# A change to a kernel

A Trainium2 kernel in raw Bass. Each change is traced through the code before it is run; then its result is given, and at the end why.

## The inputs

From the reference program:

~~~python
kernel_name = 'mk_lm_tower_d1_tok_ids1024_r4_292143'
~~~

The reference program's inputs, by name, type and shape:

~~~text
x: int32 [16, 512]
L0_tok_emb0: float32 [5000, 256]
L0_tok_emb1: float32 [5000, 64]
L0_tok_emb2: float32 [40000, 16]
L0_tok_emb3: float32 [217735, 4]
L0_tok_proj0: float32 [256, 256]
L0_tok_proj1: float32 [256, 64]
L0_tok_proj2: float32 [256, 16]
L0_tok_proj3: float32 [256, 4]
L0_attn_nu_log: float32 [256]
L0_attn_theta_log: float32 [256]
L0_attn_B_re: float32 [256, 256]
L0_attn_B_im: float32 [256, 256]
L0_attn_C_re: float32 [256, 256]
L0_attn_C_im: float32 [256, 256]
L0_attn_D_skip: float32 [256]
L0_ffn_clip_x: float32 [1]
L0_ffn_clip_down: float32 [1]
L0_ffn_w_gate: float32 [704, 256]
L0_ffn_w_up: float32 [704, 256]
L0_ffn_w_down: float32 [256, 704]
~~~

## The kernel

This version passes the check below. Parts that the changes do not touch are left out, as marked.

~~~python
from contextlib import ExitStack
import concourse.bass as bass
from concourse import mybir
F32 = mybir.dt.float32
F16 = mybir.dt.float16
BF16 = mybir.dt.bfloat16
I32 = mybir.dt.int32
ALU = mybir.AluOpType
ACT = mybir.ActivationFunctionType
AX = mybir.AxisListType
ALLMAX = bass.bass_isa.ReduceOp.max
P = 128
EPS = 1e-5
QMAX = 127.0
CUTS = (0, 5000, 10000, 50000, 267735)
ROUND = 12582912.0
B_SCALE = 16.0
TAU = 8
LOG2E = 1.4426950408889634
LN2_HI, LN2_LO = 0.693359375, -2.12194440054690583e-4
TWO_PI_HI, TWO_PI_LO = 6.28125, 1.9353071795864769e-3
EXP_C = (1 / 5040, 1 / 720, 1 / 120, 1 / 24, 1 / 6, 0.5, 1.0)
SIN_C = (1 / 362880, -1 / 5040, 1 / 120, -1 / 6)
COS_C = (-1 / 3628800, 1 / 40320, -1 / 720, 1 / 24, -0.5)
def first(n):
    return isinstance(n, int) and n == 0
def lm_tower(nc, x, tables, first_unit, proj, nu_log, theta_log, B_re, B_im, C_re, C_im, D_skip,
             clip_x, clip_down, w_gate, w_up, w_down, out, spill):
    NSEQ, T = x.shape
    D, NH, FF = proj[0].shape[0], nu_log.shape[0], w_gate.shape[0]
    NG, J = NSEQ // 4, T // TAU
# ... lines 32 to 36 left out
    NU = NS // 4
    HU = 11 * 512
    assert J == 64 and D == 256 and NH == 256 and sum(WID) == 340 and FF == 5 * P + 64
    with ExitStack() as ctx:
        def sb(name, shape, dt=F32):
            return ctx.enter_context(nc.sbuf_tensor(name, shape, dt))
        arena = sb("arena", [P, 52736])
        def at(start, n, dt=F32):
            v = arena[:, start:start + n]
            return v if dt == F32 else v.bitcast(dt)
        WORK = NU * HU
        Hid = at(0, WORK).rearrange("p (u c t) -> p u c t", c=11, t=512)
        Res = at(WORK - NT * D, NT * D).rearrange("p (n q d) -> p n q d", q=2, d=D)
        Bhi = at(0, 4096, F16).rearrange("p (t k m) -> p t k m", k=2, m=512)
        Blo = at(4096, 4096, F16).rearrange("p (t k m) -> p t k m", k=2, m=512)
        Ct = at(8192, 8192).rearrange("p (t c r d) -> p t c r d", c=2, r=2, d=D)
        Loc = at(16384, 9216).rearrange("p (c t w) -> p c t w", c=2, w=512)
# ... lines 54 to 61 stand in the diff
        EmbT = at(WORK + 768, 768).rearrange("p (q k) -> p q k", q=2)
        Hin = at(WORK + 1536, 512).rearrange("p (q d) -> p q d", q=2)
        Xn = at(WORK + 2048, 512).rearrange("p (q d) -> p q d", q=2)
        Xhi = at(WORK + 2560, 256, F16).rearrange("p (k t) -> p k t", k=2)
        Xlo = at(WORK + 2816, 256, F16).rearrange("p (k t) -> p k t", k=2)
        PT = at(WORK + 3072, 768).rearrange("p (k d) -> p k d", k=3)
        Full = at(WORK + 3840, 1024).rearrange("p (c w) -> p c w", c=2)
        R1 = at(WORK + 4864, 512).rearrange("p (r b j) -> p r b j", r=2, b=4)
        R2 = at(WORK + 5376, 512).rearrange("p (r b j) -> p r b j", r=2, b=4)
        A8 = at(WORK + 5888, 512).rearrange("p (c w) -> p c w", c=2)
        Drow = at(WORK + 6400, 256)
        LATE = WORK + 6656
        Mask = at(LATE, 256).rearrange("p (i n) -> p i n", i=4)
        Idx = at(LATE + 256, NT, I32)
        FT = at(LATE + 320, 256).rearrange("p (c r j) -> p c r j", c=2, r=2)
# ... lines 77 to 82 stand in the diff
        Full2 = at(26112, 1024).rearrange("p (c w) -> p c w", c=2)
        Wraw = [at(1536 * i, 1536).rearrange("p (r k) -> p r k", r=FC) for i in range(2)]
        Draw = at(3072, 2 * FF).rearrange("p (m i) -> p m i", m=2)
        Wint = [at(4480 + 768 * i, 768, BF16).rearrange("p (r k) -> p r k", r=FC) for i in range(2)]
        Dint = at(6016, 768, BF16).rearrange("p (m i) -> p m i", m=2)
        WT = [at(WORK + 768 * i, 768, BF16).rearrange("p (k i) -> p k i", k=2) for i in range(2)]
        DT = at(WORK + 1536, 768, BF16).rearrange("p (c h) -> p c h", c=FC)
        Z = at(WORK + 2304, 1024).rearrange("p (i d) -> p i d", d=D)
        Xint = at(WORK + 3328, 512, BF16).rearrange("p (i d) -> p i d", d=D)
        Xq = [at(WORK + 3840 + 512 * e, 512, BF16).rearrange("p (k t) -> p k t", k=2) for e in range(2)]
        Sil = [at(WORK + a, 512) for a in (4864, 5376, 6144)]
        Srow = at(WORK + 5888, 256)
        A2, B2, V2, Y2 = (at(LATE + 64 * i, NT) for i in range(4))
        T2 = at(LATE + 256, 2 * NT).rearrange("p (i n) -> p i n", i=2)
        Hq = [at(a, 2816, BF16).rearrange("p (c t) -> p c t", c=11) for a in (WORK + 2304, 0)]
        Ring = [at(WORK + s, 512).rearrange("p (q d) -> p q d", q=2) for s in (5120, 6144, 6656, 7168)]
        Yt = [at(WORK + 512 * i, 512).rearrange("p (q d) -> p q d", q=2) for i in range(2)]
        assert WORK + 7680 == 52736
        idf = sb("idf", [P, P])
        idb = sb("idb", [P, P], BF16)
        RP = sb("RP", [P, 2, TAU])
        SC = sb("SC", [P, 48])
        TMP = at(WORK + 3840, 128)
        LN = at(LATE + 576, 32)
# ... lines 107 to 112 stand in the diff
        SIGX, SIGH = cols(16), cols(17)
        SX, INVX, SH, INVH = cols(18), cols(19), cols(20), cols(21)
        C1, S1, GAM = cols(22, 2), cols(24, 2), cols(26, 2)
        SWD, INVD = cols(28, 2), cols(30, 2)
        EPSC = cols(32)
# ... lines 118 to 121 left out
        psH = ctx.enter_context(nc.psum_tensor("psH", [P, 2, D], F32))
        psX = ctx.enter_context(nc.psum_tensor("psX", [P, 2, 256], F32))
        psB = ctx.enter_context(nc.psum_tensor("psB", [P, 2, 512], F32))
        psC = ctx.enter_context(nc.psum_tensor("psC", [P, 2, 512], F32))
        GateP = [psE[:, 0, :], psE[:, 1, :], psC[:, 0, :]]
        UpP = [psB[:, 0, :], psB[:, 1, :], psC[:, 1, :]]
# ... lines 128 to 137 stand in the diff
            "amax amax_all x_scale zq zclip x_int xqT_ps xq gu_ps silu hidden "
            "hmax hmax_all h_scale ones_ready diag_ready srow_ps "
            "hz hclip hq y_ps y_sb y_added").split()}
        gathered = [ctx.enter_context(nc.semaphore(f"gathered{i}")) for i in range(3)]
# ... lines 142 to 145 left out
        def _(sp):
            xv = x.rearrange("(g b) (j t) -> b j g t", b=2, t=TAU)
            for b in range(2):
                sp.dma_start(Ids[64 * b:64 * b + 64, :].rearrange("p (g t) -> p g t", t=TAU),
                             xv[b]).then_inc(s["ids_in"], 16)
            with nc.allow_non_contiguous_dma(reason="a few hundred scalars, once"):
                sp.dma_start(ARG[:, 0:2], nu_log.rearrange("(c p) -> p c", p=P)).then_inc(s["args_in"], 16)
                sp.dma_start(ARG[:, 2:4], theta_log.rearrange("(c p) -> p c", p=P)).then_inc(s["args_in"], 16)
            for i, c in ((4, clip_x), (5, clip_down)):
                sp.dma_start(ARG[:, i:i + 1], c.rearrange("(o n) -> o n", o=1).to_broadcast([P, 1])
                             ).then_inc(s["args_in"], 16)
            k = 0
            for p, w in zip(proj, WID):
# ... lines 159 to 165 stand in the diff
            def spill_steps(first, count):
                with sp.Fori(first, first + count) as n:
                    sp.wait_ge(s["h1_kept"], n + 2)
                    sp.dma_start(spill[:, bass.ds(n, 1), :],
                                 Res[:, bass.ds(n, 1), :, :].rearrange("p n q d -> p n (q d)")
                                 ).then_inc(s["spilled"], 16)
            spill_steps(0, NS - TAU)
            sp.wait_ge(s["u_ps"], 2 * NS)
            for i, w in enumerate((w_gate, w_up)):
                sp.dma_start(Wraw[i][:, 0:5, :], w[0:5 * P, :].rearrange("(r p) k -> p r k", p=P)
                             ).then_inc(s["wraw_in"], 16)
                for e in range(2):
                    sp.dma_start(Wraw[i][64 * e:64 * e + 64, 5, :], w[5 * P:FF, :]).then_inc(s["wraw_in"], 16)
            sp.dma_start(Draw, w_down.rearrange("(m p) i -> p m i", p=P)).then_inc(s["wraw_in"], 16)
            spill_steps(NS - TAU, TAU)
            sp.wait_ge(s["spilled"], 16 * NS)
            sp.wait_ge(s["h_scale"], 1)
            outv = out.rearrange("(g q b) t d -> g q (b t) d", q=2, b=2).rearrange("g q (p t) d -> g t p q d", t=TAU)
            def load(n, i):
                sp.dma_start(Ring[i].rearrange("p (o q) d -> p o (q d)", o=1), spill[:, bass.ds(n, 1), :]
# ... lines 186 to 188 left out
            def store_steps(g, last):
                for t in range(TAU):
                    i = t % 4
                    sp.wait_ge(s["y_added"], g * TAU + (t + 1))
                    sp.dma_start(outv[g, t], Ring[i]
# ... lines 194 to 197 left out
                    if t == 0 and not isinstance(g, int):
                        sp.wait_ge(stored[j], g * 32)
                    elif t or g:
                        sp.wait_ge(stored[j], g * 32 + 16 * ((t + 3) // 4))
                    load(g * TAU + (t + 3), j)
            store_steps(0, False)
            with sp.Fori(1, NG - 1) as g:
                store_steps(g, False)
            store_steps(NG - 1, True)
            for i in range(4):
                sp.wait_ge(stored[i], 16 * NS // 4)
        @block.gpsimd
        def _(pool):
            pool.memset(idf[:, :], 0.0).then_inc(s["ident"], 1)
            pool.wait_ge(s["ident"], 1)
            pool.affine_select(out=idf[:, :], in_=idf[:, :], compare_op=ALU.not_equal, fill=1.0, base=0,
                               pattern=[[-1, P]], channel_multiplier=1).then_inc(s["ident"], 1)
            pool.wait_ge(s["ident"], 2)
            pool.tensor_copy(idb[:, :], idf[:, :]).then_inc(s["ident"], 1)
            pool.memset(EPSC, EPS).then_inc(s["ident"], 1)
# ... lines 218 to 220 left out
            pool.memset(A8, 0.0).then_inc(s["filled"], 1)
            def gather(n):
# ... lines 223 to 225 left out
                for q in range(2):
                    c = (2 * g + q) * TAU + t
                    pool.indirect_dma_start(Gat[:, n % 3, q, :], None, tables,
                                            bass.IndirectOffsetOnAxis(ap=Idx[:, c:c + 1], axis=0)
# ... lines 230 to 242 left out
            def residual(n):
                pool.wait_ge(s["x_ready"], n + 1)
                pool.tensor_tensor(Res[:, n, :, :], Xn,
                                   Drow.rearrange("p (o d) -> p o d", o=1).to_broadcast([P, 2, D]),
                                   ALU.mult).then_inc(s["skip_term"], 1)
                pool.wait_ge(s["skip_term"], n + 1)
                pool.tensor_tensor(Res[:, n, :, :], Res[:, n, :, :], Hin, ALU.add).then_inc(s["res_ready"], 1)
            pool.wait_ge(s["index_ready"], 1)
            for n in range(3):
                gather(n)
# ... lines 253 to 262 stand in the diff
            for n in range(NS):
                residual(n)
                if n + 3 < NS:
                    mask(n + 3)
# ... lines 267 to 272 left out
            with pool.Fori(0, NG) as g:
# ... lines 274 to 279 left out
        def _(act):
            act.wait_ge(s["projT_ps"], 1)
            act.activation(PT[:, 0:2, :], psC[:, 0, :].rearrange("p (k d) -> p k d", k=2), ACT.Copy
                           ).then_inc(s["projT_sb"], 1)
            act.activation(TMP[:, 44:45], idf[:, 0:1], ACT.Copy).then_inc(s["h1_kept"], 1)
            act.activation(PT[0:KE - 256, 2, :], psC[0:KE - 256, 1, 0:D], ACT.Copy).then_inc(s["projT_sb"], 1)
            act.wait_ge(s["gamma_sq"], 1)
            act.activation(TMP[:, 0:2], GAM, ACT.Sqrt).then_inc(s["gamma_rt"], 1)
            def embT(n):
                act.wait_ge(s["emb_ps"], n + 1)
                if not first(n):
                    act.wait_ge(s["h_ps"], n)
                act.activation(EmbT, psE[:, :, 0:384], ACT.Copy).then_inc(s["emb_sb"], 1)
            def statistics(n):
                act.wait_ge(s["h_ps"], n + 1)
                if not first(n):
                    act.wait_ge(s["res_ready"], n)
                for q in range(2):
                    last = act.activation(Hin[:, q, :], psH[:, q, :], ACT.Copy, accum_out=LN[:, q:q + 1])
                last.then_inc(s["h_sb"], 1)
                act.wait_ge(s["h_sb"], n + 1)
                act.activation(LN[:, 2:4], LN[:, 0:2], ACT.Copy, scale=-1 / D).then_inc(s["mean1"], 1)
                act.wait_ge(s["mean1"], n + 1)
                if not first(n):
# ... lines 304 to 309 left out
                act.activation(LN[:, 6:8], LN[:, 4:6], ACT.Sqrt, scale=1 / D, bias=EPSC).then_inc(s["sd_ready"], 1)
            def normed(n):
                act.wait_ge(s["ln_ready"], n + 1)
                for q in range(2):
                    last = act.activation(Xn[:, q, :], Hin[:, q, :], ACT.Identity, scale=LN[:, 8 + q:9 + q],
                                          bias=LN[:, 10 + q:11 + q])
                last.then_inc(s["x_ready"], 1)
            def x_high(n):
                act.wait_ge(s["xT_ps"], n + 1)
                if not first(n):
                    act.wait_ge(s["u_ps"], 2 * n)
                act.activation(Xhi, psX[:, :, :], ACT.Copy).then_inc(s["x_hi"], 1)
            def put_away(n, src=Hout):
                act.wait_ge(s["h1"], n + 2)
                for q in range(2):
                    last = act.activation(Res[:, n, q, :], src[:, q, :], ACT.Copy, accum_out=LN[:, 12 + q:13 + q])
                last.then_inc(s["sum2"], 1)
                act.wait_ge(s["sum2"], n + 1)
                act.activation(NM2[:, bass.ds(n * 2, 2)], LN[:, 12:14], ACT.Copy, scale=-1 / D)
                act.activation(LN[:, 14:16], LN[:, 12:14], ACT.Copy, scale=-1 / D).then_inc(s["mean2"], 1)
# ... lines 330 to 335 left out
                act.activation(SQ2[:, bass.ds(n * 2, 2)], LN[:, 16:18], ACT.Copy).then_inc(s["stat2"], 1)
            def step(n, keeps):
                statistics(n + 2)
                embT(n + 3)
                normed(n + 2)
# ... lines 341 to 361 stand in the diff
            x_high(0)
# ... lines 363 to 369 stand in the diff
            statistics(NS - 1)
            normed(NS - 1)
            put_away(NS - 4 - TAU)
            x_high(NS - 2)
# ... lines 374 to 380 left out
            for i in range(2):
                for r in range(FC):
                    act.activation(Wraw[i][:, r, :], Wraw[i][:, r, :], ACT.Copy, scale=INVW[:, i, r:r + 1])
                put_away(NS - TAU + 2 + i, (Hout, Hout2)[i])
            for m in range(2):
                last = act.activation(Draw[:, m, :], Draw[:, m, :], ACT.Copy, scale=INVD[:, m:m + 1])
# ... lines 387 to 389 left out
            for i in range(2):
                act.wait_ge(s["w_ps"], i + 1)
                for k in range(2):
                    act.activation(WT[i][:, k, :], WP[i][k][:, 0:768], ACT.Copy).then_inc(s["w_sb"], 1)
                put_away(NS - 2 + i, (Hout, Hout2)[i])
            act.wait_ge(s["w_ps"], 3)
            for k in range(2):
                act.activation(DT[:, 3 * k:3 * k + 3, :].rearrange("p c h -> p (c h)"), WP[0][k][:, 0:3 * D], ACT.Copy
# ... lines 398 to 400 left out
            def normed2(k, i):
                if i == 0 and not first(k):
                    act.wait_ge(s["x_int"], k)
                c = k * 4 + i
                act.activation(Z[:, i, :], Res[:, 2 * k + i // 2, i % 2, :], ACT.Identity,
                               scale=A2[:, bass.ds(c, 1)], bias=B2[:, bass.ds(c, 1)]).then_inc(s["zq"], 1)
            def x_ints(k, e):
                act.wait_ge(s["xqT_ps"], k + 1)
                act.activation(Xq[e], psX[:, :, :].bitcast(BF16), ACT.Copy).then_inc(s["xq"], 1)
            def gates(u, e, more):
                for c in range(FC):
                    k = (u * 2 + e) * FC + c
                    act.wait_ge(s["gu_ps"], k + 1)
                    if not (isinstance(k, int) and k < 3):
# ... lines 415 to 430 left out
            with act.Fori(1, NU - 1) as u:
# ... lines 432 to 436 left out
            with act.Fori(0, NU) as u:
                for a, b in ((10, 11), (0, 5), (5, 10)):
                    act.activation(Hid[:, u, a:b, :], Hid[:, u, a:b, :], ACT.Copy, scale=INVH).then_inc(s["hz"], 1)
        @block.vector
        def _(dve):
            links = [0]
            def link(ins):
                links[0] += 1
                ins.then_inc(s["chain"], 1)
                dve.wait_ge(s["chain"], links[0])
            def ts(*a):
                link(dve.tensor_scalar(*a))
            def tt(*a):
                link(dve.tensor_tensor(*a))
            def stt(*a):
                link(dve.scalar_tensor_tensor(*a))
            def exponential(dst, src, n):
                a, r, q = TMP[:, 0:n], TMP[:, 8:8 + n], TMP[:, 16:16 + n]
                ts(r, src, -87.0, 88.0, ALU.max, ALU.min)
                ts(a, r, LOG2E, ROUND, ALU.mult, ALU.add)
                ts(a, a, -ROUND, None, ALU.add)
                stt(r, a, -LN2_HI, r, ALU.mult, ALU.add)
                stt(r, a, -LN2_LO, r, ALU.mult, ALU.add)
                ts(q, r, EXP_C[0], None, ALU.mult)
                for c in EXP_C[1:]:
                    stt(q, q, c, r, ALU.add, ALU.mult)
# ... lines 463 to 473 stand in the diff
                last = dve.tensor_scalar(Ge[:, i, :], Idf, float(cut), None, ALU.is_ge)
            link(last)
            link(dve.tensor_tensor(Mask, Ge[:, 0:4, :], Ge[:, 1:5, :], ALU.subtract))
            link(dve.memset(Off, 0.0))
            for i, w in enumerate(WID):
                ts(Term, Idf, float(w // 4), float(first_unit[i] - CUTS[i] * (w // 4)), ALU.mult, ALU.add)
                tt(Term, Term, Mask[:, i, :], ALU.mult)
                tt(Off, Off, Term, ALU.add)
            dve.tensor_copy(Idx, Off).then_inc(s["index_ready"], 1)
            dve.wait_ge(s["args_in"], 64)
            ts(ARG[:, 4:6], ARG[:, 4:6], -1.0, None, ALU.mult)
            exponential(E1, ARG, 6)
            ts(E1[:, 4:6], E1[:, 4:6], 1.0, None, ALU.add)
# ... lines 487 to 565 stand in the diff
                def link_ln(ins):
                    base[0] += 1
                    ins.then_inc(s["ln_chain"], 1)
                    dve.wait_ge(s["ln_chain"], n * LNK + base[0])
                y, t, v = LN[:, 18:20], LN[:, 20:22], LN[:, 22:24]
                dve.wait_ge(s["sd_ready"], n + 1)
                dve.tensor_scalar(v, LN[:, 4:6], 1 / D, EPS, ALU.mult, ALU.add)
# ... lines 573 to 580 left out
            def x_low(n):
                dve.wait_ge(s["x_hi"], n + 1)
                dve.tensor_tensor(Xlo, psX[:, :, :], Xhi, ALU.subtract).then_inc(s["x_lo"], 1)
            def scan(n, t):
                if not (isinstance(n, int) and n < TAU) and n is not t:
                    dve.wait_ge(s["full"], n - (TAU - 1))
                for c in range(2):
                    dve.wait_ge(s["u_ps"], n * 2 + (c + 1))
                    dve.scalar_tensor_tensor(Loc[:, c, t + 1, :], Loc[:, c, t, :], RP[:, c, 0:1], psB[:, c, :],
# ... lines 590 to 592 left out
            def carries(g, c):
# ... lines 594 to 599 left out
                full = [P, 2, 4, J]
                cs, sn = (FT[:, c, r, :].rearrange("p (o u j) -> p o u j", o=1, u=1) for r in range(2))
                dve.tensor_tensor(R1.rearrange("p r b j -> p (r b) j"), last.rearrange("p r b j -> p (r b) j"),
                                  cs.rearrange("p o u j -> p (o u) j").to_broadcast([P, 8, J]), ALU.mult)
                link_c(dve.tensor_tensor(R2.rearrange("p r b j -> p (r b) j"), last.rearrange("p r b j -> p (r b) j"),
                                         sn.rearrange("p o u j -> p (o u) j").to_broadcast([P, 8, J]), ALU.mult))
                dve.tensor_tensor(R1[:, 0], R1[:, 0], R2[:, 1], ALU.add)
                link_c(dve.tensor_tensor(R1[:, 1], R1[:, 1], R2[:, 0], ALU.subtract))
                for r in range(2):
                    ins = dve.tensor_tensor_scan(R2[:, r].rearrange("p b j -> p (b j)"), A8[:, c, :],
                                                 R1[:, r].rearrange("p b j -> p (b j)"), 0.0, ALU.mult, ALU.add)
                link_c(ins)
                z = R2[:, :, :, 0:J - 1].rearrange("p r b j -> p (r b) j")
                ca = Car[:, c, :, :, 1:J]
                cs1, sn1 = (FT[:, c, r, 1:J].rearrange("p (o j) -> p o j", o=1) for r in range(2))
                dve.tensor_tensor(ca.rearrange("p r b j -> p (r b) j"), z, cs1.to_broadcast([P, 8, J - 1]), ALU.mult)
                w = R1[:, :, :, 0:J - 1]
                link_c(dve.tensor_tensor(w.rearrange("p r b j -> p (r b) j"), z,
                                         sn1.to_broadcast([P, 8, J - 1]), ALU.mult))
                dve.tensor_tensor(ca[:, 0], ca[:, 0], w[:, 1], ALU.subtract)
                link_c(dve.tensor_tensor(ca[:, 1], ca[:, 1], w[:, 0], ALU.add))
                assert base[0] == (c + 1) * CHK
            def complete(n, t, full=Full, buffers=1):
                if not first(n):
                    dve.wait_ge(s["c_ps"], (n + 1 - buffers) * 2)
                for c in range(2):
                    last = dve.scalar_tensor_tensor(full[:, c, :], Car[:, c, :, :, :].rearrange("p r b j -> p (r b j)"),
                                                    RP[:, c, t:t + 1] if isinstance(t, int) else RP[:, c, bass.ds(t, 1)],
                                                    Loc[:, c, t + 1, :], ALU.mult, ALU.add)
                last.then_inc(s["full"], 1)
            def residual(n, ps=psC, hout=Hout, buffers=1):
# ... lines 631 to 633 left out
                if not first(n):
                    dve.wait_ge(s["stat1"], n)
                dve.tensor_tensor(hout, Res[:, n, :, :], ps[:, :, 0:D], ALU.add).then_inc(s["h1"], 1)
            def extremes(n, hout=Hout):
                dve.wait_ge(s["h1"], n + 2)
                dve.tensor_reduce(MM[:, 0, bass.ds(n * 2, 2)], hout, AX.X, ALU.max)
                dve.tensor_reduce(MM[:, 1, bass.ds(n * 2, 2)], hout, AX.X, ALU.min).then_inc(s["stat1"], 1)
            dve.wait_ge(s["filled"], 4)
            dve.memset(TMP[:, 0:1], 0.0).then_inc(s["h1"], 1)
# ... lines 643 to 652 stand in the diff
                if reads:
                    residual(n - TAU - 1)
                carries(g - 1, 1)
                x_low(n + 1)
# ... lines 657 to 660 left out
            def step(n, t, more=2):
                if more > 1:
                    layernorm(n + 2)
                residual(n - TAU - 1)
                complete(n - TAU, t)
                extremes(n - TAU - 1)
                scan(n, t)
                if more:
                    x_low(n + 1)
            opening(1, TAU, False)
            step(TAU + 1, 1)
            with dve.Fori(2, TAU) as t:
                step(t + TAU, t)
            with dve.Fori(2, NG - 1) as g:
                opening(g, g * TAU, True)
                with dve.Fori(1, TAU) as t:
                    step(g * TAU + t, t)
            opening(NG - 1, NS - TAU, True)
            with dve.Fori(1, TAU - 2) as t:
                step(t + (NS - TAU), t)
            step(NS - 2, TAU - 2, 1)
            step(NS - 1, TAU - 1, 0)
# ... lines 683 to 689 left out
            def last_pair(t):
                n = NS - TAU + t
                residual(n, psC, Hout, 1 if t == 0 else 2)
                if t + 2 < TAU:
                    complete(n + 2, t + 2, Full, 2)
                extremes(n, Hout)
                residual(n + 1, psB, Hout2, 2)
                if t + 3 < TAU:
                    complete(n + 3, t + 3, Full2, 2)
                extremes(n + 1, Hout2)
            last_pair(0)
            dve.wait_ge(s["wraw_in"], 16 * 7)
            for i in range(2):
                dve.tensor_reduce(SW[:, i, :], Wraw[i], AX.X, ALU.max, apply_absolute_value=True)
            link(dve.tensor_reduce(SWD, Draw, AX.X, ALU.max, apply_absolute_value=True))
            ts(SW[:, :, :], SW[:, :, :], 1 / QMAX, None, ALU.mult)
            ts(SWD, SWD, 1 / QMAX, None, ALU.mult)
# ... lines 707 to 719 stand in the diff
            dve.tensor_scalar(V2, SQ2, 1 / D, EPS, ALU.mult, ALU.add).then_inc(s["var2_ready"], 1)
            link(dve.tensor_tensor(T2[:, 0, :], MM[:, 0, :], NM2, ALU.add))
            link(dve.scalar_tensor_tensor(T2[:, 1, :], MM[:, 1, :], -1.0, NM2, ALU.mult, ALU.subtract))
            tt(T2[:, 0, :], T2[:, 0, :], T2[:, 1, :], ALU.max)
            dve.wait_ge(s["sd2_ready"], 1)
            link(dve.reciprocal(A2, Y2))
            tt(V2, V2, A2, ALU.mult)
            tt(V2, V2, A2, ALU.mult)
            ts(V2, V2, -0.5, 1.5, ALU.mult, ALU.add)
            tt(A2, A2, V2, ALU.mult)
            tt(T2[:, 0, :], T2[:, 0, :], A2, ALU.mult)
            dve.tensor_reduce(AMAX, T2[:, 0, :], AX.X, ALU.max).then_inc(s["amax"], 1)
            dve.wait_ge(s["amax_all"], 1)
            ts(SX, AMAXA, SIGX, 1 / QMAX, ALU.mult, ALU.mult)
            link(dve.reciprocal(INVX, SX))
            ts(A2, A2, INVX, None, ALU.mult)
            tt(B2, NM2, A2, ALU.mult)
            dve.tensor_scalar(SW[:, :, :], SW[:, :, :], SX, None, ALU.mult).then_inc(s["x_scale"], 1)
            def largest(u, i, a, b):
                dve.tensor_reduce(HM[:, bass.ds(u * 5 + i, 1)], Hid[:, u, a:b, :], AX.XY, ALU.max,
                                  apply_absolute_value=True)
            def x_round(k):
# ... lines 742 to 744 left out
                if not first(k):
                    dve.wait_ge(s["xqT_ps"], k)
                dve.tensor_scalar(Xint, Z, ROUND, -ROUND, ALU.add, ALU.add).then_inc(s["x_int"], 1)
# ... lines 748 to 797 left out
            def results(u, i):
# ... lines 799 to 801 left out
                dve.tensor_tensor(Yt[i % 2], YP[i], Srow.rearrange("p (o d) -> p o d", o=1)
                                  .to_broadcast([P, 2, D]), ALU.mult).then_inc(s["y_sb"], 1)
# ... lines 804 to 820 left out
        def _(pe):
            pe.wait_ge(s["ident"], 3)
# ... lines 823 to 827 left out
            last.then_inc(s["projT_ps"], 1)
# ... lines 829 to 834 left out
            last.then_inc(s["CT_ps"], 1)
            def emb(n):
# ... lines 837 to 839 left out
                for q in range(2):
                    for k in range(3):
                        last = pe.transpose(psE[:, q, k * P:(k + 1) * P], Emb[:, q, k * P:(k + 1) * P], idf[:, :])
                last.then_inc(s["emb_ps"], 1)
            def project(n):
                pe.wait_ge(s["emb_sb"], n + 1)
                if not first(n):
# ... lines 847 to 853 left out
            def x_turned(n):
                pe.wait_ge(s["x_ready"], n + 1)
                if not first(n):
                    pe.wait_ge(s["x_lo"], n)
                for q in range(2):
                    for k in range(2):
                        last = pe.transpose(psX[:, k, q * P:(q + 1) * P], Xn[:, q, k * P:(k + 1) * P], idf[:, :])
                last.then_inc(s["xT_ps"], 1)
            def drive(n, t):
                pe.wait_ge(s["x_lo"], n + 1)
                if not first(n):
                    pe.wait_ge(s["local"], n * 2)
                for c in range(2):
                    for r in range(2):
                        m = (2 * c + r) * P
                        j = 0
                        for k in range(2):
                            for w, v in ((Bhi, Xhi), (Bhi, Xlo), (Blo, Xhi)):
                                last = pe.matmul(psB[:, c, r * D:(r + 1) * D], w[:, t, k, m:m + P], v[:, k, :],
# ... lines 873 to 875 left out
            def read_out(n, t, q, last_group=False):
                full, ps = ((Full, psC), (Full2, psB))[last_group and t % 2]
# ... lines 878 to 882 left out
                        pe.wait_ge(s["h1"], n if last_group and t else n + 1)
                for c in range(2):
                    for r in range(2):
                        last = pe.matmul(ps[:, q, 0:D], full[:, c, r * 256 + q * P:r * 256 + (q + 1) * P],
# ... lines 887 to 911 stand in the diff
                    project(n + 2)
                if more > 2:
                    emb(n + 3)
                if more:
                    x_turned(n + 1)
                if before is not None:
                    for q in range(2):
                        read_out(n - TAU - 1, before, q)
                drive(n, t)
            step(0, 0, 3, None)
            with pe.Fori(1, TAU) as t:
                step(t, t, 3, None)
            step(TAU, 0, 3, None)
            with pe.Fori(1, TAU) as t:
                step(t + TAU, t, 3, t - 1)
            with pe.Fori(2, NG - 1) as g:
                step(g * TAU, 0, 3, TAU - 1)
                with pe.Fori(1, TAU) as t:
                    step(g * TAU + t, t, 3, t - 1)
            step(NS - TAU, 0, 3, TAU - 1)
            with pe.Fori(1, TAU - 3) as t:
                step(t + (NS - TAU), t, 3, t - 1)
            for more in (2, 1, 0):
                step(NS - 1 - more, TAU - 1 - more, more, TAU - 2 - more)
            for q in range(2):
                read_out(NS - 1 - TAU, TAU - 1, q)
            def last_outputs(ts):
                for t in ts:
# ... lines 940 to 950 left out
            for c in range(FC):
                for m in range(2):
                    last = pe.transpose(WP[0][c // 3][:, (c % 3) * D + m * P:(c % 3) * D + (m + 1) * P],
                                        Dint[:, m, c * P:(c + 1) * P], idb[:, :])
            last.then_inc(s["w_ps"], 1)
            def x_turned2(k):
                pe.wait_ge(s["x_int"], k + 1)
                if not first(k):
                    pe.wait_ge(s["xq"], k)
# ... lines 960 to 964 left out
            def gate_up(u, e, more):
                pe.wait_ge(s["xq"], u * 2 + (e + 1))
# ... lines 967 to 1039 left out
~~~

## The check

Each version is built for the chip and then run in the instruction-level simulator with its race detector on. The run must end, and the outputs must be finite and agree with the reference within bounds. A version can fail by a data race, a semaphore race, a deadlock, NaN or inf, wrong values, a read of memory that it has not written, or a refusal by the build. The simulator fills memory that was never written with NaN and refuses most reads of bytes that still belong to an earlier tile.

## Change 1, to the kernel above

~~~diff
--- before.py
+++ after.py
@@ -54,8 +54,8 @@
         Gat = at(25600, 1536).rearrange("p (b q d) -> p b q d", q=2, d=D)
         Hout = at(27136, 512).rearrange("p (q d) -> p q d", q=2)
         Car = at(27648, 1024).rearrange("p (c r b j) -> p c r b j", c=2, r=2, b=4)
-        V = at(16896, 2048).rearrange("p (c r w) -> p c r w", c=2, r=2)
-        Tv = at(18944, 2048).rearrange("p (c r w) -> p c r w", c=2, r=2)
+        V = at(16896, 1024).rearrange("p (c r w) -> p c r w", c=2, r=2)
+        Tv = at(17920, 1024).rearrange("p (c r w) -> p c r w", c=2, r=2)
         Craw = at(21504, 1024).rearrange("p (r m h) -> p r m h", r=2, m=2)
         Praw = at(22528, 2 * KE).rearrange("p (m k) -> p m k", k=KE)
         Emb = at(WORK, 768).rearrange("p (q k) -> p q k", q=2)
@@ -77,6 +77,7 @@
         Ids = at(LATE + 576, NT, I32)
         Idf = at(LATE + 640, NT)
         Ge = at(LATE + 704, 5 * NT).rearrange("p (i n) -> p i n", i=5)
+        Tc = at(WORK + 4864, 1024).rearrange("p (c r w) -> p c r w", c=2, r=2)
         Off = at(WORK + 4864, NT)
         Term = at(WORK + 4928, NT)
         Hout2 = at(25600, 512).rearrange("p (q d) -> p q d", q=2)
@@ -107,6 +108,7 @@
         MM = at(LATE + 640, 2 * NT).rearrange("p (i n) -> p i n", i=2)
         NM2, SQ2 = at(LATE + 768, NT), at(LATE + 832, NT)
         Junk = [at(LATE + 896, 128, BF16), sb("Junk", [P, 256], BF16)[:, :]]
+        FTt = at(LATE + 640, 128).rearrange("p (i c k) -> p i c k", i=2, c=2)
         def cols(a, n=1):
             return SC[:, a:a + n]
         ARG, E1, AMAX, AMAXA, HMAX, HMAXA = cols(0, 6), cols(6, 6), cols(12), cols(13), cols(14), cols(15)
@@ -128,10 +130,11 @@
         YP = [psH[:, :, :], psX[:, :, :]] + [q[:, 0, :].rearrange("p (q d) -> p q d", q=2) for q in (psE, psB)]
         WP = [[psE[:, k, :].bitcast(BF16) for k in range(2)],
               [q[:, :, :].rearrange("p q d -> p (q d)").bitcast(BF16) for q in (psH, psX)]]
+        BTP = (psB, psC)
         s = {name: ctx.enter_context(nc.semaphore(name)) for name in (
             "ids_in proj_in args_in B_in C_in D_in wraw_in spilled "
             "ident filled index_ready gamma_sq gamma_rt chain "
-            "projT_ps projT_sb CT_ps BT_ps B_hi B_lo turned turn_terms C_kept "
+            "projT_ps projT_sb CT_ps BT_ps B_hi B_lo turned turn_terms C_turned C_terms "
             "masked emb_ps emb_sb h_ps h_sb var_ready sd_ready mean1 ln_scale ln_ready x_ready skip_term res_ready "
             "xT_ps x_hi x_lo u_ps local full c_ps h1 h1_kept stat1 sum2 mean2 stat2 ln_chain coarse "
             "w_scaled w_scaling w_int w_ps w_sb var2_ready sd2_ready "
@@ -159,7 +162,7 @@
                 sp.dma_start(Praw[:, :, k:k + w], p.rearrange("(m p) k -> p m k", p=P)).then_inc(s["proj_in"], 16)
                 k += w
             for r, m in ((0, B_re), (1, B_im)):
-                sp.dma_start(V[:, :, r, 0:D], m.rearrange("(c p) d -> p c d", p=P)).then_inc(s["B_in"], 16)
+                sp.dma_start(V[:, :, r, :], m.rearrange("(c p) d -> p c d", p=P)).then_inc(s["B_in"], 16)
             for r, m in ((0, C_re), (1, C_im)):
                 sp.dma_start(Craw[:, r, :, :], m.rearrange("(m p) h -> p m h", p=P)).then_inc(s["C_in"], 16)
             sp.dma_start(Drow, D_skip.rearrange("(o n) -> o n", o=1).to_broadcast([P, D])).then_inc(s["D_in"], 16)
@@ -253,10 +256,6 @@
             for n in range(2):
                 mask(n)
                 gather(n + 3)
-            with pool.Fori(0, TAU) as t:
-                pool.wait_ge(s["turned"], t + 1)
-                pool.tensor_copy(Ct[:, bass.ds(t, 1), :, :, :].rearrange("p t c r d -> p (t c) r d"),
-                                 V[:, :, :, D:2 * D]).then_inc(s["C_kept"], 1)
             mask(2)
             gather(5)
             pool.wait_ge(s["D_in"], 16)
@@ -341,21 +340,8 @@
                 if keeps:
                     put_away(n - TAU - 1)
                 x_high(n + 1)
+            act.wait_ge(s["ident"], 4)
             embT(0)
-            def turn(t):
-                act.wait_ge(s["turned"], t + 1)
-                for c in range(2):
-                    for r in range(2):
-                        last = act.activation(Tv[:, c, r, :], V[:, c, 1 - r, :], ACT.Copy, scale=S1[:, c:c + 1])
-                last.then_inc(s["turn_terms"], 1)
-            def b_high(t):
-                act.wait_ge(s["BT_ps"], t + 1)
-                act.activation(Bhi[:, t, :, :], psB[:, :, :], ACT.Copy).then_inc(s["B_hi"], 1)
-            with act.Fori(0, TAU - 1) as t:
-                turn(t)
-                b_high(t)
-            b_high(TAU - 1)
-            act.wait_ge(s["ident"], 4)
             statistics(0)
             embT(1)
             normed(0)
@@ -363,7 +349,32 @@
             statistics(1)
             embT(2)
             normed(1)
-            with act.Fori(0, TAU + 1) as n:
+            def turn(t):
+                act.wait_ge(s["turned"], t + 1)
+                for c in range(2):
+                    for r in range(2):
+                        last = act.activation(Tv[:, c, r, :], V[:, c, 1 - r, :], ACT.Copy, scale=S1[:, c:c + 1])
+                last.then_inc(s["turn_terms"], 1)
+            def b_high(t, odd):
+                act.wait_ge(s["BT_ps"], t + 1)
+                act.activation(Bhi[:, t, :, :], BTP[odd][:, :, :], ACT.Copy).then_inc(s["B_hi"], 1)
+            def turn_c(t):
+                act.wait_ge(s["C_turned"], t + 1)
+                for c in range(2):
+                    for r in range(2):
+                        last = act.activation(Tc[:, c, r, :], Ct[:, t, c, 1 - r, :], ACT.Copy, scale=S1[:, c:c + 1])
+                last.then_inc(s["C_terms"], 1)
+            with act.Fori(0, TAU // 2 - 1) as v:
+                for odd in range(2):
+                    turn(v * 2 + odd)
+                    b_high(v * 2 + odd, odd)
+            turn(TAU - 2)
+            b_high(TAU - 2, 0)
+            b_high(TAU - 1, 1)
+            with act.Fori(0, TAU - 1) as n:
+                step(n, False)
+                turn_c(n)
+            for n in range(TAU - 1, TAU + 1):
                 step(n, False)
             with act.Fori(TAU + 1, NS - 3) as n:
                 step(n, True)
@@ -463,11 +474,6 @@
                 ts(a.bitcast(I32), a, 127.0, None, ALU.add)
                 ts(a.bitcast(I32), a.bitcast(I32), 23, None, ALU.logical_shift_left)
                 stt(dst, q, 1.0, a, ALU.add, ALU.mult)
-            def turn_by(dre, dim, are, aim, bre, bim, tmp):
-                ts(tmp, aim, bim, None, ALU.mult)
-                stt(dre, are, bre, tmp, ALU.mult, ALU.subtract)
-                ts(tmp, aim, bre, None, ALU.mult)
-                stt(dim, are, bim, tmp, ALU.mult, ALU.add)
             dve.wait_ge(s["ids_in"], 32)
             link(dve.tensor_copy(Idf, Ids))
             for i, cut in enumerate(CUTS):
@@ -487,79 +493,61 @@
             link(dve.reciprocal(SC[:, 16:18], E1[:, 4:6]))
             ts(ARG[:, 0:2], E1[:, 0:2], -1.0, None, ALU.mult)
             ts(ARG[:, 4:6], E1[:, 0:2], -2.0, None, ALU.mult)
-            exponential(TMP[:, 24:30], ARG, 6)
-            link(dve.tensor_copy(RP[:, :, 0], TMP[:, 24:26]))
+            th, a, t, t2 = E1[:, 2:4], TMP[:, 32:34], TMP[:, 34:36], TMP[:, 36:38]
+            qs, qc = TMP[:, 38:40], TMP[:, 40:42]
+            xa, xr, xq = TMP[:, 0:6], TMP[:, 8:14], TMP[:, 16:22]
+            dve.tensor_scalar(xr, ARG, -87.0, 88.0, ALU.max, ALU.min)
+            ts(a, th, 1 / (TWO_PI_HI + TWO_PI_LO), ROUND, ALU.mult, ALU.add)
+            dve.tensor_scalar(xa, xr, LOG2E, ROUND, ALU.mult, ALU.add)
+            ts(a, a, -ROUND, None, ALU.add)
+            dve.tensor_scalar(xa, xa, -ROUND, None, ALU.add)
+            stt(t, a, -TWO_PI_HI, th, ALU.mult, ALU.add)
+            dve.scalar_tensor_tensor(xr, xa, -LN2_HI, xr, ALU.mult, ALU.add)
+            stt(t, a, -TWO_PI_LO, t, ALU.mult, ALU.add)
+            dve.scalar_tensor_tensor(xr, xa, -LN2_LO, xr, ALU.mult, ALU.add)
+            ts(t, t, 0.25, None, ALU.mult)
+            dve.tensor_scalar(xq, xr, EXP_C[0], None, ALU.mult)
+            tt(t2, t, t, ALU.mult)
+            dve.tensor_scalar(qs, t2, SIN_C[0], None, ALU.mult)
+            dve.tensor_scalar(qc, t2, COS_C[0], None, ALU.mult)
+            stt(xq, xq, EXP_C[1], xr, ALU.add, ALU.mult)
+            for i in range(1, 4):
+                dve.scalar_tensor_tensor(qs, qs, SIN_C[i], t2, ALU.add, ALU.mult)
+                dve.scalar_tensor_tensor(qc, qc, COS_C[i], t2, ALU.add, ALU.mult)
+                stt(xq, xq, EXP_C[i + 1], xr, ALU.add, ALU.mult)
+            dve.scalar_tensor_tensor(S1, qs, 1.0, t, ALU.add, ALU.mult)
+            dve.scalar_tensor_tensor(qc, qc, COS_C[4], t2, ALU.add, ALU.mult)
+            stt(xq, xq, EXP_C[5], xr, ALU.add, ALU.mult)
+            dve.tensor_scalar(C1, qc, 1.0, None, ALU.add)
+            stt(xq, xq, EXP_C[6], xr, ALU.add, ALU.mult)
+            dve.tensor_tensor(qs, S1, S1, ALU.mult)
+            ts(xa.bitcast(I32), xa, 127.0, None, ALU.add)
+            dve.scalar_tensor_tensor(S1, S1, 2.0, C1, ALU.mult, ALU.mult)
+            ts(xa.bitcast(I32), xa.bitcast(I32), 23, None, ALU.logical_shift_left)
+            dve.tensor_scalar(C1, qs, -2.0, 1.0, ALU.mult, ALU.add)
+            stt(TMP[:, 24:30], xq, 1.0, xa, ALU.add, ALU.mult)
+            dve.tensor_copy(RP[:, :, 0], TMP[:, 24:26])
             ts(GAM, TMP[:, 28:30], -1.0, 1.0, ALU.mult, ALU.add)
-            link(dve.tensor_scalar(GAM, GAM, EPS, None, ALU.add))
-            th, a, t, t2, q = E1[:, 2:4], TMP[:, 32:34], TMP[:, 34:36], TMP[:, 36:38], TMP[:, 38:40]
-            ts(a, th, 1 / (TWO_PI_HI + TWO_PI_LO), ROUND, ALU.mult, ALU.add)
-            ts(a, a, -ROUND, None, ALU.add)
-            stt(t, a, -TWO_PI_HI, th, ALU.mult, ALU.add)
-            stt(t, a, -TWO_PI_LO, t, ALU.mult, ALU.add)
-            ts(t, t, 0.25, None, ALU.mult)
-            tt(t2, t, t, ALU.mult)
-            ts(q, t2, SIN_C[0], None, ALU.mult)
-            for c in SIN_C[1:]:
-                stt(q, q, c, t2, ALU.add, ALU.mult)
-            stt(S1, q, 1.0, t, ALU.add, ALU.mult)
-            ts(q, t2, COS_C[0], None, ALU.mult)
-            for c in COS_C[1:]:
-                stt(q, q, c, t2, ALU.add, ALU.mult)
-            ts(C1, q, 1.0, None, ALU.add)
-            def double(re, im):
-                tt(q, im, im, ALU.mult)
+            ts(GAM, GAM, EPS, None, ALU.add)
+            dve.memset(TMP[:, 30:31], 0.0).then_inc(s["gamma_sq"], 1)
+            def double(re, im, q):
+                dve.tensor_tensor(q, im, im, ALU.mult)
                 stt(im, im, 2.0, re, ALU.mult, ALU.mult)
                 ts(re, q, -2.0, 1.0, ALU.mult, ALU.add)
-            double(C1, S1)
-            double(C1, S1)
-            dve.memset(TMP[:, 30:31], 0.0).then_inc(s["gamma_sq"], 1)
+            double(C1, S1, qs)
             dve.wait_ge(s["gamma_rt"], 1)
             link(dve.reciprocal(TMP[:, 2:4], TMP[:, 0:2]))
             tt(TMP[:, 2:4], TMP[:, 2:4], GAM, ALU.mult)
             tt(TMP[:, 2:4], TMP[:, 2:4], TMP[:, 0:2], ALU.add)
             ts(GAM, TMP[:, 2:4], 0.5 / B_SCALE, None, ALU.mult)
             dve.wait_ge(s["B_in"], 32)
+            dve.tensor_scalar(V[:, :, :, :], V[:, :, :, :], B_SCALE, None, ALU.mult).then_inc(s["turned"], 1)
             dve.wait_ge(s["CT_ps"], 1)
             for c in range(2):
                 for r in range(2):
-                    dve.tensor_scalar(V[:, c, r, 0:D], V[:, c, r, 0:D], B_SCALE, None, ALU.mult)
-                    last = dve.tensor_scalar(V[:, c, r, D:2 * D], psB[:, c, r * D:(r + 1) * D], GAM[:, c:c + 1],
+                    last = dve.tensor_scalar(Ct[:, 0, c, r, :], psB[:, c, r * D:(r + 1) * D], GAM[:, c:c + 1],
                                              1.0 - 2.0 * r, ALU.mult, ALU.mult)
-            last.then_inc(s["turned"], 1)
-            def b_low(t):
-                dve.wait_ge(s["B_hi"], t + 1)
-                dve.tensor_tensor(Blo[:, t, :, :], psB[:, :, :], Bhi[:, t, :, :], ALU.subtract).then_inc(s["B_lo"], 1)
-            with dve.Fori(0, TAU - 1) as t:
-                b_low(t)
-                dve.wait_ge(s["turn_terms"], t + 1)
-                dve.wait_ge(s["BT_ps"], t + 1)
-                dve.wait_ge(s["C_kept"], t + 1)
-                for c in range(2):
-                    for r in range(2):
-                        last = dve.scalar_tensor_tensor(V[:, c, r, :], V[:, c, r, :], C1[:, c:c + 1], Tv[:, c, r, :],
-                                                        ALU.mult, ALU.subtract if r else ALU.add)
-                last.then_inc(s["turned"], 1)
-            b_low(TAU - 1)
-            for c in range(2):
-                for a, b in ((0, 1), (1, 2), (3, 4)):
-                    ts(RP[:, c, a + 1:a + 1 + b], RP[:, c, 0:b], RP[:, c, a:a + 1], None, ALU.mult)
-                ts(A8[:, c, :].rearrange("p (b j) -> p b j", j=J)[:, :, 1:J],
-                   A8[:, c, :].rearrange("p (b j) -> p b j", j=J)[:, :, 1:J], RP[:, c, TAU - 1:TAU], None, ALU.add)
-            link(dve.tensor_copy(TMP[:, 40:42], C1))
-            link(dve.tensor_copy(TMP[:, 42:44], S1))
-            for _ in range(3):
-                double(TMP[:, 40:42], TMP[:, 42:44])
-            link(dve.memset(FT[:, :, 0, 0:1], 1.0))
-            link(dve.memset(FT[:, :, 1, 0:1], 0.0))
-            link(dve.tensor_copy(FT[:, :, 0, 1], TMP[:, 40:42]))
-            link(dve.tensor_copy(FT[:, :, 1, 1], TMP[:, 42:44]))
-            for c in range(2):
-                m = 1
-                while m < J:
-                    k = min(m, J - 1 - m)
-                    turn_by(FT[:, c, 0, m + 1:m + 1 + k], FT[:, c, 1, m + 1:m + 1 + k], FT[:, c, 0, 1:1 + k],
-                            FT[:, c, 1, 1:1 + k], FT[:, c, 0, m:m + 1], FT[:, c, 1, m:m + 1], TMP[:, 64:64 + k])
-                    m *= 2
+            last.then_inc(s["C_turned"], 1)
             LNK = 4
             def layernorm(n):
                 base = [0]
@@ -643,10 +631,75 @@
             layernorm(0)
             x_low(0)
             layernorm(1)
-            with dve.Fori(0, TAU) as t:
+            def b_low(t, odd):
+                dve.wait_ge(s["B_hi"], t + 1)
+                dve.tensor_tensor(Blo[:, t, :, :], BTP[odd][:, :, :], Bhi[:, t, :, :], ALU.subtract
+                                  ).then_inc(s["B_lo"], 1)
+            def turn(t):
+                dve.wait_ge(s["turn_terms"], t + 1)
+                dve.wait_ge(s["BT_ps"], t + 1)
+                for c in range(2):
+                    for r in range(2):
+                        last = dve.scalar_tensor_tensor(V[:, c, r, :], V[:, c, r, :], C1[:, c:c + 1], Tv[:, c, r, :],
+                                                        ALU.mult, ALU.subtract if r else ALU.add)
+                last.then_inc(s["turned"], 1)
+            with dve.Fori(0, TAU // 2 - 1) as v:
+                for odd in range(2):
+                    turn(v * 2 + odd)
+                    b_low(v * 2 + odd, odd)
+            turn(TAU - 2)
+            b_low(TAU - 2, 0)
+            b_low(TAU - 1, 1)
+            def turn_c(t):
+                dve.wait_ge(s["C_terms"], t + 1)
+                for c in range(2):
+                    for r in range(2):
+                        last = dve.scalar_tensor_tensor(Ct[:, t + 1, c, r, :], Ct[:, t, c, r, :], C1[:, c:c + 1],
+                                                        Tc[:, c, r, :], ALU.mult, ALU.subtract if r else ALU.add)
+                last.then_inc(s["C_turned"], 1)
+            def angles(m):
+                k = min(m, J - 1 - m)
+                for c in range(2):
+                    for i, im in ((0, 1), (1, 0)):
+                        last = dve.tensor_scalar(FTt[:, i, c, 0:k], FT[:, c, 1, 1:1 + k], FT[:, c, im, m:m + 1],
+                                                 None, ALU.mult)
+                link(last)
+                for c in range(2):
+                    for i in range(2):
+                        last = dve.scalar_tensor_tensor(FT[:, c, i, m + 1:m + 1 + k], FT[:, c, 0, 1:1 + k],
+                                                        FT[:, c, i, m:m + 1], FTt[:, i, c, 0:k], ALU.mult,
+                                                        ALU.add if i else ALU.subtract)
+                link(last)
+            for t in range(TAU):
                 layernorm(t + 2)
                 scan(t, t)
                 x_low(t + 1)
+                if t < TAU - 1:
+                    turn_c(t)
+                if t == 0:
+                    e8re, e8im = TMP[:, 40:42], TMP[:, 42:44]
+                    dve.tensor_copy(e8re, C1)
+                    link(dve.tensor_copy(e8im, S1))
+                    for _ in range(3):
+                        double(e8re, e8im, TMP[:, 38:40])
+                    dve.memset(FT[:, :, 0, 0:1], 1.0)
+                    dve.memset(FT[:, :, 1, 0:1], 0.0)
+                    dve.tensor_copy(FT[:, :, 0, 1], e8re)
+                    link(dve.tensor_copy(FT[:, :, 1, 1], e8im))
+                elif t < 6:
+                    if t == 1:
+                        angles(1)
+                    angles(2 ** t)
+                elif t == 6:
+                    for a, b in ((0, 1), (1, 2), (3, 4)):
+                        for c in range(2):
+                            last = dve.tensor_scalar(RP[:, c, a + 1:a + 1 + b], RP[:, c, 0:b], RP[:, c, a:a + 1],
+                                                     None, ALU.mult)
+                        link(last)
+                    for c in range(2):
+                        blocks = A8[:, c, :].rearrange("p (b j) -> p b j", j=J)[:, :, 1:J]
+                        last = dve.tensor_scalar(blocks, blocks, RP[:, c, TAU - 1:TAU], None, ALU.add)
+                    link(last)
             def opening(g, n, reads):
                 carries(g - 1, 0)
                 layernorm(n + 2)
@@ -707,13 +760,13 @@
             link(dve.reciprocal(INVW[:, :, :], SW[:, :, :]))
             dve.reciprocal(INVD, SWD).then_inc(s["w_scaled"], 1)
             last_pair(2)
-            last_pair(4)
             dve.wait_ge(s["w_scaling"], 1)
             for i in range(2):
                 dve.tensor_scalar(Wint[i], Wraw[i], ROUND, -ROUND, ALU.add, ALU.add)
             dve.tensor_scalar(Dint[:, :, 0:FF], Draw, ROUND, -ROUND, ALU.add, ALU.add)
             dve.tensor_scalar(Dint[:, :, FF:FF + 64], Draw[:, :, FF - 64:FF], ROUND, -ROUND, ALU.add, ALU.add
                               ).then_inc(s["w_int"], 1)
+            last_pair(4)
             last_pair(6)
             dve.wait_ge(s["stat1"], NS)
             dve.wait_ge(s["stat2"], NS)
@@ -887,25 +940,28 @@
                                          Ct[:, t, c, r, :], start=c + r == 0, stop=c + r == 2)
                 last.then_inc(s["c_ps"], 1)
             emb(0)
-            def b_turned(t):
-                pe.wait_ge(s["turned"], t + 1)
-                if not first(t):
-                    pe.wait_ge(s["B_lo"], t)
-                for c in range(2):
-                    for r in range(2):
-                        for k in range(2):
-                            m = (2 * c + r) * P
-                            last = pe.transpose(psB[:, k, m:m + P], V[:, c, r, k * P:(k + 1) * P], idf[:, :])
-                last.then_inc(s["BT_ps"], 1)
-            b_turned(0)
-            with pe.Fori(1, TAU) as t:
-                b_turned(t)
             pe.wait_ge(s["projT_sb"], 2)
             project(0)
             emb(1)
             x_turned(0)
             project(1)
             emb(2)
+            def b_turned(t, odd):
+                pe.wait_ge(s["turned"], t + 1)
+                if not (isinstance(t, int) and t < 2):
+                    pe.wait_ge(s["B_lo"], t - 1)
+                for c in range(2):
+                    for r in range(2):
+                        for k in range(2):
+                            m = (2 * c + r) * P
+                            last = pe.transpose(BTP[odd][:, k, m:m + P], V[:, c, r, k * P:(k + 1) * P], idf[:, :])
+                last.then_inc(s["BT_ps"], 1)
+            pe.wait_ge(s["C_turned"], 1)
+            for t in range(2):
+                b_turned(t, t)
+            with pe.Fori(1, TAU // 2) as v:
+                for odd in range(2):
+                    b_turned(v * 2 + odd, odd)
             pe.wait_ge(s["B_lo"], TAU)
             def step(n, t, more, before):
                 if more > 1:
~~~

### Trace

1. Hunks in order.
- V and Tv shrink to 1024 words each, at 16896 and 17920.
- New Tc at WORK+4864 (1024 words) and FTt at LATE+640 (128 words).
- BTP = (psB, psC). Semaphore C_kept goes; C_turned and C_terms arrive.
- The B load fills V[:, :, r, :].
- Pool loses its copy loop into Ct.
- ACT: B turns move after normed(1), turn_c is added to steps 0 to 6, and steps 7 and 8 become static.
- DVE: exponential and sine interleaved, Ct[0] written directly, B turns and the C, FT, RP, A8 work moved later.
- DVE: last_pair(4) moves after w_int.
- PE: b_turned moves after emb(2) and alternates two PSUM tensors.

2. Sizes. WORK + 7680 = 52736 gives WORK = 45056 and NU = 8, so NS = 32. V is 2*2*256 = 1024 words, 16896 to 17920, and Tv ends at 18944. Loc is at 16384 with 4608 words per c, so V covers Loc[:, 0, 1:3] and Tv covers Loc[:, 0, 3:5]. Does scan(0), writing Loc[:, 0, 1], hit a live V? It waits for u_ps 1, which PE raises after `pe.wait_ge(s["B_lo"], TAU)` and all its transposes. DVE itself has passed turn_terms 7, so ACT's last reads of V are over. The boundary rows Loc[:, c, 0] (16384 and 20992) lie outside V and Tv.

3. Interleaved arithmetic on DVE. The Trainium skill (VectorE) warns that a same-engine read-after-write is not safe by DRAIN alone, so each unlinked result needs a linked operation before its use.
- xr clamp, then linked a, then xa reads xr. xa, linked a, xa again, linked t, xr reads xa. xr, linked t, xr, linked scale, xq.
- qs and qc start after linked t2, and each round of three ends in a linked xq.
- `S1` (unlinked) is followed by linked xq before `qs = S1*S1`. `C1 = qc + 1` is followed by linked xq before S1 reads C1. qs is followed by linked integer operations before `C1 = -2 qs + 1`.
- The linked wait follows the unlinked instruction on a strict FIFO, so every producer is covered.

4. Values. xq uses EXP_C[1], then [2..4] in the loop, then [5], [6]: all seven with [0]. qs uses SIN_C[1..3]; qc uses COS_C[1..3], then [4]. The inline q, S1, C1 lines are one doubling, and `double(C1, S1, qs)` is the second, matching the quarter angle. In `double`, q is unlinked, the linked im follows, then re reads q. TMP slices stop at 44, clear of ACT's TMP[:, 44:45]. ACT's write of TMP[:, 0:2] waits for gamma_sq, after the linked last read of xa.

5. Ct[0]. DVE reads psB after CT_ps and writes Ct[:, 0], sign 1 - 2r, raising C_turned once. PE's first b_turned overwrites psB; it is preceded by `pe.wait_ge(s["C_turned"], 1)`. psC held the projection transposes; ACT's reads finish by projT_sb 2, which PE waits for before project(0). Both banks are free.

6. B pipeline by hand. turned = 1 after scaling.
- t=0: PE transposes into psB, BT_ps 1. ACT writes Tv, then Bhi[0]. DVE waits turn_terms 1 and BT_ps 1, rewrites V, turned 2, then b_low(0), B_lo 1.
- t=1: PE into psC after turned 2. ACT turn(1) also waits turned 2, so DVE has finished Tv.
- t=2: PE waits turned 3 and `B_lo >= t - 1` = 1, so psB has been read by ACT and DVE.
- t=5 (v=2, odd=1): B_lo 4 means t=3 has left psC.
- t=7: turned 8 = 1 + 7 turns; B_lo 6 frees psC after t=5. ACT and DVE each make seven turns and eight b_high/b_low.

The Trainium skill (PSUM) makes same-bank overlap of two engines an error, reads included: b_low waits for B_hi of its t, and the next ACT read of that bank needs BT_ps t+3, behind B_lo t+1. No collision.

7. Does moving the turns after normed(1) create a cycle? PE runs emb(0), project(0), emb(1), x_turned(0), project(1), emb(2), none needing turned. ACT has embT(0), statistics(0), embT(1), normed(0), x_high(0), statistics(1), embT(2), normed(1), all fed by those. DVE reaches layernorm(0) after Ct[0], which needs only CT_ps, gamma_rt and loads. Pool no longer waits for turned; mask(2) keeps its own waits, whose lines are left out. statistics(1) needs res_ready 1, and pool gets there through D_in and x_ready 1. No cycle appears.

8. C turning. ACT turn_c(t) waits C_turned t+1, writes Tc, C_terms t+1; DVE waits C_terms t+1, writes Ct[t+1], C_turned t+2. Trips: t=0 needs 1; t=3 needs 4, from DVE turn_c(2); t=6 writes Ct[7]. DVE's read of its own Ct[t] is ordered through ACT's wait. Tc is rewritten only after C_turned shows DVE has read it. Cycle? ACT turn_c(t) follows step(t), whose x_high(t+1) needs drive(t), needing x_low(t) and scan(t-1), both in DVE trip t-1. DVE trip t-1 ends with turn_c(t-1), fed by ACT's earlier trip. Progress is strictly forward.

9. Tc shares bytes with Off, Term, R1 and R2. Off and Term are finished on DVE before C_turned 1; R1 and R2 first appear in carries, after every turn_c on the same queue. PE reads Ct in read_out, which consumes Full; complete comes after turn_c(6) on DVE. The wait inside read_out is left out, but psC data also depends on Full. Whether a left-out line still names C_kept cannot be seen.

10. Angles. t=1 does m=1, 2; t=2..5 do 4, 8, 16, 32; k at 32 is 31, so FTt's 32 columns fit. i=0: aim*bim, then are*bre minus it; i=1: aim*bre, then are*bim plus it. This equals turn_by. Reads 1..k and m, writes m+1.. are disjoint, with links between. FTt covers MM, Idf and Ge[0], all DVE-owned: Idf and Ge die before index_ready, MM starts at extremes(0) after group 0. RP columns 1 to 7 and A8 are done at t=6, before complete and carries; A8's memset is covered by filled 4.

11. Static scans: with integer n < TAU the full wait is skipped, as `n is t` also skips it. All `link` calls sit outside `dve.Fori`, so chain counts are static.

12. w_int before last_pair(4). DVE waits w_scaling, from ACT, whose printed work before the Draw scaling needs only last_pair(2), already issued. Lines 387 to 389 are left out; printed lines show the Draw scalings before them. Wint and Dint overwrite old Blo after wraw_in, itself behind u_ps 64. PE can only receive w_int sooner.

13. Weighing. No fault was found. The riskiest new access is PE's b_turned into psC while ACT and DVE still read the previous odd turn; `pe.wait_ge(s["B_lo"], t - 1)` closes it. Remaining doubt lies in left-out lines and subtle ordering. The forecast is that the version passes.

Verdict before the run: it passes the check (chance of passing: 86 in 100).

### Result

The version passed the check.

## Why change 1 passed

A near version failed with a data race:

~~~text
PsumBankConflict: PSUM bank conflict (core 0): Activation READ(psH) and the earlier PE WRITE(psH) both use PSUM bank 2, partitions 0-31, and nothing orders them: the earlier instruction is PE instruction #478 and engine Activation is only synchronized with PE instructions through #472.
Prior Instruction I-4018 :  PE Matmult out=[dt.float32@psH_set+256:[[512, 128], [1, 256]]] in=[dt.float32@arena_set+48640:[[52736, 84], [1, 256]], dt.float32@arena_set+46464:[[52736, 84], [1, 128]]] start_tensor_calc=False stop_tensor_calc=True tile_size=(128, 128) tile_position=(0, 0)  update:S[h_ps]++1
[cut]
~~~

From that version to this one:

~~~diff
--- before.py
+++ after.py
@@ -376,6 +376,4 @@
                 turn_c(n)
             for n in range(TAU - 1, TAU + 1):
-                step(n, False)
-            with act.Fori(0, TAU + 1) as n:
                 step(n, False)
             with act.Fori(TAU + 1, NS - 3) as n:
~~~

The fragile place is how ACT's step sequence is split. It must run each n once and in order, because every wait inside it is a fixed count for that n. Here `act.Fori(0, TAU - 1)` gives n = 0 to 6, `range(TAU - 1, TAU + 1)` gives 7 and 8, and `act.Fori(TAU + 1, NS - 3)` starts at 9. So `act.wait_ge(s["h_ps"], n + 1)` in `statistics` really waits for the projection that it reads.

The near version kept the old `with act.Fori(0, TAU + 1) as n:` after these. Step 8 had already waited for h_ps 11 in statistics(10), and its embT(11) lets PE go on towards project(11). The repeated step 0 then calls statistics(2), whose wait for h_ps 3 is long met, and it reads psH with nothing ordering it behind PE's newer matmul. The message fits: ACT's READ(psH) is synchronized with PE only through #472, while #478, a matmul that raises h_ps, writes the same bank. That the read is statistics(2) against project(11) is likely, not named.

The rule comes from the message, and the Trainium skill's PSUM page agrees: two engines on one bank and quadrant at once collide.

On a chip. No chip run of this version is shown, and a pass in the simulator leaves that open.

The trace in hindsight. Steps 6 and 8, on the B and C pipelines, carried the pass. Step 8 is false in "DVE trip t-1 ends with turn_c(t-1)": in trips 0 to 6 turn_c is followed by the doublings, an `angles` call or the RP and A8 work. That tail waits only on chain, so the absence of a cycle stands. Step 7's "all fed by those" is too wide as well: `normed` waits for ln_ready, which points to DVE's layernorm, and statistics(1) waits for res_ready, which Pool raises; neither closes a cycle.

The trace never counted ACT's steps across its three loops, which is where the near version broke; step 1 only noted that turn_c is added to steps 0 to 6 and that steps 7 and 8 become static. Steps 7, 9 and 12 leaned on left-out lines: mask's waits, a possible leftover C_kept and the lines before w_scaling. The pass settles these for the simulator only.

To carry over. When a loop whose waits are counts of its index is split or partly unrolled, list the indices of all the pieces and check that each runs once and in order: a repeated index meets its waits at once and leaves its PSUM reads unordered.
